# A change to a kernel

A Trainium2 kernel in raw Bass. Each change is traced through the code before it is run; then its result is given, and at the end why.

## The inputs

From the reference program:

~~~python
kernel_name = 'mk_recurrent_d2_jaxref_r8_7bb7ac'
~~~

The reference program's inputs, by name, type and shape:

~~~text
L0_attn_x: float32 [2, 1024, 128]
L0_attn_Wqkv: float32 [128, 384]
L0_attn_bqkv: float32 [384]
L0_attn_Wproj: float32 [128, 128]
L0_attn_bproj: float32 [128]
L0_ffn_norm_gamma: float32 [128]
L0_ffn_slot_norm_gamma: float32 [128]
L0_ffn_slot_embeds: float32 [8, 64, 128]
L0_ffn_w1: float32 [8, 128, 512]
L0_ffn_b1: float32 [8, 512]
L0_ffn_w2: float32 [8, 512, 128]
L0_ffn_b2: float32 [8, 128]
L1_attn_w_qkv: float32 [384, 128]
L1_attn_b_qkv: float32 [384]
L1_attn_w_out: float32 [128, 128]
L1_attn_b_out: float32 [128]
L1_ffn_wg: float32 [128, 16]
L1_ffn_bg: float32 [16]
L1_ffn_w1: float32 [16, 128, 32]
L1_ffn_b1: float32 [16, 32]
L1_ffn_w2: float32 [16, 32, 128]
L1_ffn_b2: float32 [16, 128]
L1_ffn_gamma: float32 [128]
L1_ffn_beta: float32 [128]
~~~

## The kernel

This version passes the check below. Parts that the changes do not touch are left out, as marked.

~~~python
from contextlib import ExitStack
import concourse.bass as bass
import numpy as np
from concourse import mybir
F32 = mybir.dt.float32
BF16 = mybir.dt.bfloat16
I32 = mybir.dt.int32
ALU = mybir.AluOpType
ACT = mybir.ActivationFunctionType
AX = mybir.AxisListType
P = 128
B, T, E = 2, 1024, 128
NT = B * T // P
TB = T // P
H, D = 16, 8
HG = 4
# ... lines 17 to 30 left out
BANK = 512
LN_EPS = 1e-5
NE0, SL0, HID0 = 8, 64, 512
NB0 = NE0 * SL0 // P
HC0 = HID0 // P
NE1, F1 = 16, 32
FC1 = NE1 * F1 // P
CAP = T // 2
QC = 4
QW = T // QC
ROUNDS = 15
ROUTES = 4
BURST_END = (("hid", NE0 - 1), ("hid1", 1, FC1 - 1), ("hid1", 2, FC1 - 1), ("hid1", 3, FC1 - 1))
UNITS, STEP = [], []
for half in range(2):
    first = 4 * half
# ... lines 47 to 56 left out
NU = len(UNITS)
RING = NU // 3
# ... lines 59 to 65 left out
def place(step, head, j):
    first, count = STEP[step][0], STEP[step][1]
    for u in range(first, first + count):
        for piece in UNITS[u]:
            if piece[0] == j and piece[1] == head:
                return u, piece
# ... lines 72 to 95 stand in the diff
    "xr": (0, "", (("POOL", 3.7),)), "vg": (0, "", (("POOL", 0.46),)), "add": (0, "", (("POOL", 2.6),)),
    "store": (0, "", (("SP", 4.0),)), "ldmax": (0, "", (("SP", 1.3),)), "ldexp": (0, "", (("SP", 4.0),)),
# ... lines 98 to 100 left out
def cost(what):
    kind, arg = what[0], what[1:]
# ... lines 103 to 105 left out
    if kind == "exp":
        return COLUMN * BANK, "A", (("ACT", 0.54),)
    if kind == "pv":
        return COLUMN4 * sum(place(arg[1], 0, j)[1][3] for j in STEP[arg[1]][3]), "", ()
# ... lines 110 to 116 stand in the diff
    L, c = (arg + (0, 0))[:2]
# ... lines 118 to 134 stand in the diff
        return [({"left": "high", "middle": "left", "low": "middle"}[kind],) + arg]
# ... lines 136 to 144 stand in the diff
        return [("emb",)]
    if kind == "lt":
        return [("xrT", 2 * (L // NB0) + 1), ("xrT", 2 * (L // NB0)), ("embT",)] + ([("disp", L - 2, 1)] if L >= 2 else [])
# ... lines 148 to 158 stand in the diff
        return [("hid", 2 * L + 1)]
# ... lines 160 to 182 stand in the diff
        return [("routes", ROUTES - 1)]
    if kind == "count":
        return [("total", L - 1)] if L else [("rT",)]
    if kind == "total":
        return [("count", L)]
    if kind == "limit":
        return [("total", ROUNDS - 1)]
# ... lines 190 to 202 stand in the diff
    if kind == "ldexp":
        return [("ldmax", n)] + ([("exp", n - 2, NU - 1)] if n >= 2 else [])
# ... lines 205 to 212 left out
    if kind == "exp":
        unit = n * NU + u - RING
# ... lines 215 to 236 left out
    if kind == "res":
        return [("add", 1, L)]
    return []
def streams():
# ... lines 241 to 266 stand in the diff
    made.append([("shift", n) for n in groups])
    made.append([("exp", n, u) for n in groups for u in range(NU)])
    made.append([("mask", n, s) for n in groups for s in range(NS) if STEP[s][4]])
# ... lines 270 to 277 left out
def schedule():
    rows = streams()
    price, tail, users, follows = {}, {}, {}, {}
    for row in rows:
        for k, what in enumerate(row):
# ... lines 283 to 287 left out
        pe, ring, takers = price[what]
        return pe + sum(us + HOP for _, us in takers) + (LAND if takers and takers[0][0] == "SP" or what[0] == "shift" else 0.0)
    def behind(what):
        pe, ring, takers = price[what]
# ... lines 292 to 294 left out
        return max(ends, default=0.0)
    stack = list(price)
    while stack:
        what = stack[-1]
# ... lines 299 to 305 left out
    clock = dict.fromkeys(ENGINES, 0.0)
    size = {"A": 3, "D": 2}
    rings = {"A": [0.0] * 3, "D": [0.0] * 2}
# ... lines 309 to 315 stand in the diff
            what = row[-1]
            kind = what[0]
            if burst and kind != burst and (kind == "exp" or kind in GELU or kind in ("silu", "es", "lt", "lg")):
# ... lines 319 to 333 stand in the diff
        kind = what[0]
        pe, ring, takers = price[what]
# ... lines 336 to 340 left out
        for engine, us in takers:
# ... lines 342 to 347 left out
        if kind in GELU:
# ... lines 349 to 351 left out
CELL, UNIT, NTH = {}, {}, {}
for what in ORDER:
    if cost(what)[1] == "A":
        CELL[what] = len(CELL)
    elif cost(what)[1] == "D":
        UNIT[what] = len(UNIT)
    NTH[what] = 1 + sum(w[0] == what[0] for w in NTH)
def summed(n, step):
    return n * NS + step + 1
def refine(eng, own, src, guess, work):
    for _ in range(3):
        own.link(eng.tensor_tensor(work, guess, guess, ALU.mult))
        own.link(eng.tensor_tensor(work, work, src, ALU.mult))
        own.link(eng.tensor_scalar(work, work, -0.5, 1.5, ALU.mult, ALU.add))
        own.link(eng.tensor_tensor(guess, guess, work, ALU.mult))
def normalise(eng, src, dst, mv, scale, tiles):
    for t in tiles:
        last = eng.tensor_scalar(dst[:, t, :], src[:, t, :], mv[:, t, 0:1], scale[:, t:t + 1], ALU.subtract, ALU.mult)
    return last
# ... lines 371 to 373 left out
    def link(self, ins):
        self.n += 1
        ins.then_inc(self.sem, 1)
        self.eng.wait_ge(self.sem, self.n)
# ... lines 378 to 380 left out
def block_kernel(nc, a, out):
    ctx = ExitStack()
    with ctx:
        def sb(name, shape, dt=F32):
            return ctx.enter_context(nc.sbuf_tensor(name, shape, dt))
        def sem(name):
            return ctx.enter_context(nc.semaphore(name))
# ... lines 388 to 390 left out
        xn = sb("xn", [P, NT, E])
        xnT = sb("xnT", [P, NT * P])
        rot = sb("rot", [P, 2, T])
        gate = sb("gate", [P, NT, E])
        ident = sb("ident", [P, P])
        identb = sb("identb", [P, P], BF16)
        maskq = sb("maskq", [P, P], BF16)
        stat = sb("stat", [P, 7, 16])
        root = sb("root", [P, 2, 3, NT])
        eroot = sb("eroot", [P, 3, NB0])
        mv = sb("mv", [P, NT, 2])
# ... lines 402 to 404 left out
        wqk = sb("wqk", [P, 2, E])
        wv = sb("wv", [P, E])
        wp = sb("wp", [P, E])
        bqk = sb("bqk", [P, 2])
        bv = sb("bv", [P, 2])
        bpb = sb("bpb", [P, E])
        rope = sb("rope", [P, 2, 2, BANK])
# ... lines 412 to 421 left out
        attT = sb("attT", [P, 2, BANK])
# ... lines 423 to 425 left out
        top = sb("top", [P, 2, HG, TB])
        shift = sb("shift", [P, 2, HG, TB], BF16)
# ... lines 428 to 435 left out
        F = sb("F", [P, 9984])
        xr = F[:, 0:2048].rearrange("p (t e) -> p t e", t=NT)
        dispT = F[:, 2048:4096].rearrange("p (r t) -> p r t", r=2)
        disp = F[:, 4096:6144].rearrange("p (r i c) -> p r i c", r=2, i=TB)
        slotsT = F[:, 6144:7168].rearrange("p (b c) -> p b c", b=B)
# ... lines 441 to 443 left out
        eo = F[:, 8704:9728].rearrange("p (b k d) -> p b k d", b=B, k=NB0)
# ... lines 445 to 448 left out
        combT = F[:, 2048:4096].rearrange("p (r k c) -> p r k c", r=4, k=NB0)
        rw1 = F[:, 0:512]
        rw2 = F[:, 512:1024].rearrange("p (f d) -> p f d", f=FC1)
        spread = F[:, 1024:3072].bitcast(BF16).rearrange("p (q b f c) -> p q b f c", q=QC, b=B, f=FC1)
        rb2 = F[:, 3072:4096].rearrange("p (q b d) -> p q b d", q=QC, b=B)
        gam1 = F[:, 4096:4224]
        bet1 = F[:, 4224:4352]
        blocksum = F[:, 4352:4480]
        before = F[:, 4480:4608]
        bgb = F[:, 4608:4624]
        wg = F[:, 4624:4640]
# ... lines 460 to 464 left out
        taken = F[:, 5176:5432]
        takenb = F[:, 5432:5560].bitcast(BF16)
        hit, greater, equal, prefix, nought = (F[:, 5560 + 256 * n:5816 + 256 * n] for n in range(5))
        sc = [w.rearrange("p (t e) -> p t e", t=NT) for w in (taken, hit, greater, equal, prefix, nought)]
        rhid = F[:, 5560:9656].rearrange("p (s t) -> p s t", s=2 * FC1)
        ps = ctx.enter_context(nc.psum_tensor("ps", [P, 8, BANK], F32))
        def bank(n):
            return ps[:, n, :]
        def quarter(n, k):
            return ps[:, n, P * k:P * k + P]
# ... lines 475 to 477 left out
        s_ident, s_masks, s_rot = sem("identity_in"), sem("masks_in"), sem("rotation_in")
# ... lines 479 to 483 left out
        s_units_full = sem("units_full")
        s_units_read = [sem(f"units_read{s}") for s in range(2)]
        s_cells_full, s_cells_read = sem("cells_full"), sem("cells_read")
        s_stat, s_norm, s_xr = sem("row_moments"), sem("normed"), sem("soft_xr")
        s_embstat, s_emb = sem("slot_moments"), sem("soft_emb")
        s_summed, s_high, s_left, s_middle, s_low = (sem(w) for w in ("summed", "high", "less_high", "middle", "low"))
# ... lines 490 to 495 left out
        s_colmax, s_colsum, s_diag, s_rowmax, s_rsum = sem("column_max"), sem("column_sum"), sem("column_scaled"), sem("row_max"), sem("row_scale")
        s_silu = sem("gate_ready")
        s_logit, s_es, s_route, s_count = sem("logits"), sem("logit_exps"), sem("route"), sem("count")
        s_limit, s_taken, s_lnstat, s_ln = sem("limit"), sem("taken"), sem("z_moments"), sem("z_scaled")
# ... lines 500 to 503 left out
        def _(sp):
# ... lines 505 to 514 left out
            for what in ORDER:
# ... lines 516 to 549 left out
                elif kind == "shift":
                    n, = arg
                    sp.wait_ge(s_cells_read, CELL[what] + 1)
                    for part in range(2):
                        sp.dma_start(qop[KR + part:KR + part + 1, n % 2, :, :],
                                     shiftT[HG * TB * part:HG * TB * part + HG * TB, :]).then_inc(s_shift_in[n % 2], 16)
# ... lines 556 to 568 stand in the diff
                elif kind == "ldwB":
                    last = UNIT["proj", 0, 3]
                    sp.wait_ge(s_units_read[last % 2], last // 2 + 1)
# ... lines 572 to 578 stand in the diff
                        sp.dma_start(dst, a[name]).then_inc(s_f1, 16)
                elif kind == "res":
                    c, = arg
                    b, half = divmod(c, 2)
# ... lines 583 to 587 left out
        def _(pool):
# ... lines 589 to 593 left out
            for what in ORDER:
# ... lines 595 to 601 stand in the diff
                    L, c, n = arg
                    pool.wait_ge(s_summed, NTH["sum", L, c, n])
                    pool.wait_ge(s_high, NTH["high", L, c, n])
                    pool.tensor_tensor(rope[:, 0, n, :], rope[:, 0, n, :], third[:, c % 2, n, 0, :],
                                       ALU.subtract).then_inc(s_left, 1)
                elif kind == "low":
                    L, c, n = arg
                    pool.wait_ge(s_left, NTH["left", L, c, n])
# ... lines 610 to 621 stand in the diff
                    for k in range(NB0):
                        last = pool.tensor_scalar(semb[:, k, :], semb[:, k, :], eroot[:, 1, k:k + 1], None, ALU.mult)
                    own.link(last)
                    pool.tensor_tensor(semb, semb, gam0[:, 1:2, :].to_broadcast([P, NB0, E]), ALU.mult).then_inc(s_emb, 1)
                elif kind == "xr":
# ... lines 627 to 633 stand in the diff
                    pool.tensor_tensor(xr[:, four, :], xr[:, four, :], gam0[:, 0:1, :].to_broadcast([P, 4, E]),
                                       ALU.mult).then_inc(s_xr, 1)
# ... lines 636 to 642 left out
                elif kind == "mask":
                    n, step = arg
                    first, number = STEP[step][0], STEP[step][1]
                    slot = first % RING
# ... lines 647 to 667 left out
                elif kind == "add":
                    L, c = arg
                    four = slice(4 * c, 4 * c + 4)
                    unit = UNIT["proj", L, c]
# ... lines 672 to 675 left out
                elif kind == "diag":
                    u, = arg
                    pool.wait_ge(s_colsum, NTH["diag", u])
# ... lines 679 to 691 stand in the diff
                                    (identb, "identb", s_masks), (maskq, "maskq", s_masks),
                                    (wp, "wp0", s_wB), (bpb, "bpb0", s_wB), (bv, "bv", s_bv)):
                act.dma_start(dst[:], a[name]).then_inc(done, 16)
            for what in ORDER:
                kind, arg = what[0], what[1:]
                at = 4 + CELL.get(what, 0) % 3
# ... lines 698 to 728 left out
                elif kind == "disp":
                    u, half = arg
                    act.wait_ge(s_cells_full, CELL[what] + 1)
                    act.activation(disp[:, u % 2, 4 * half:4 * half + 4, :].rearrange("p i c -> p (i c)"), bank(at), ACT.Copy
# ... lines 733 to 740 stand in the diff
                    act.wait_ge(s_cells_full, CELL[what] + 1)
                    if e >= 4:
                        act.wait_ge(s_units_full, UNIT["eo", (e - 4) // 2] + 1)
# ... lines 744 to 746 left out
                elif kind == "lg":
# ... lines 748 to 753 left out
                    last.then_inc(s_units_read[pair // 2], 1)
                elif kind == "ct":
                    t, = arg
# ... lines 757 to 775 stand in the diff
                    c = arg[1]
                    act.wait_ge(s_cells_full, CELL[what] + 1)
                    act.wait_ge(s_bv, 16)
                    act.activation(attT[:, c % 2, :], bank(at), ACT.Identity, bias=bv[:, arg[0]:arg[0] + 1]).then_inc(s_cells_read, 1)
                elif kind == "es":
                    act.wait_ge(s_logit, 1)
                    act.activation(sc[1], sc[0], ACT.Exp).then_inc(s_es, 1)
                elif kind == "hid1":
# ... lines 784 to 790 stand in the diff
                    n, u = arg
                    act.wait_ge(s_cells_full, CELL[what] + 1)
# ... lines 793 to 814 left out
        def _(dve):
# ... lines 816 to 860 left out
            for what in ORDER:
                kind, arg = what[0], what[1:]
                unit = UNIT.get(what, 0)
                pair = 2 * (unit % 2)
                if kind == "stat":
                    L, c = arg
                    kinds, four = slice(0, 1 if L else 2), slice(4 * c, 4 * c + 4)
# ... lines 868 to 873 left out
                    if L == 0:
                        own.link(dve.reciprocal(root[:, 1, 0, four], root[:, 0, 0, four]))
# ... lines 876 to 901 stand in the diff
                        dve.memset(kop[64:KM, r], 1.0).then_inc(s_ones, 1)
# ... lines 903 to 943 left out
                elif kind == "heads":
                    L, b = arg
                    n = NG * L + GB * b + GB - 1
# ... lines 947 to 961 stand in the diff
                    routes(arg[0])
                elif kind == "rT":
                    dve.wait_ge(s_units_full, unit + 1)
# ... lines 965 to 994 left out
                elif kind == "offs":
                    dve.wait_ge(s_units_full, unit + 1)
                    dve.tensor_scalar(need[:, :], bank(pair)[:, 0:1], -1.0, float(CAP), ALU.mult, ALU.add
                                      ).then_inc(s_units_read[pair // 2], 1)
                    dve.wait_ge(s_units_read[pair // 2], unit // 2 + 1)
                    own.link(dve.scalar_tensor_tensor(equal, prefix, need[:, :], equal, ALU.is_le, ALU.mult))
# ... lines 1001 to 1016 stand in the diff
                elif kind == "max":
# ... lines 1018 to 1022 left out
                    dst = maxes[:, heads:heads + 2]
                    if pattern < 4:
                        src, dst = both, dst[:, :, 4 + pattern, 0]
                    elif pattern < 6:
                        i = 2 + 4 * (pattern - 4)
                        src, dst = both.rearrange("p h (n c) -> p h n c", n=2), dst[:, :, i:i + 2, 1]
# ... lines 1029 to 1041 left out
        def _(pe):
            def mm(out_, lhsT, rhs, first=True, last=True):
                return pe.matmul(out_, lhsT, rhs, start=first, stop=last)
            for what in ORDER:
                kind, arg = what[0], what[1:]
                cell, unit = CELL.get(what, 0), UNIT.get(what, 0)
                at, pair = 4 + cell % 3, 2 * (unit % 2)
                if what in CELL:
                    wait(pe, s_cells_read, cell - 2)
                if what in UNIT:
                    wait(pe, s_units_read[unit % 2], unit // 2)
# ... lines 1053 to 1059 stand in the diff
                elif kind == "v":
                    L, c = arg
                    pe.wait_ge(s_cells_read, CELL["xT", L, c] + 1)
                    pe.wait_ge(s_wA, 48 * (L + 1))
                    for k in range(4):
                        t = 4 * c + k
# ... lines 1066 to 1077 stand in the diff
                    for k in range(4):
# ... lines 1079 to 1084 stand in the diff
                    last.then_inc(s_cells_full, 1)
                elif kind == "lt":
# ... lines 1087 to 1091 left out
                elif kind == "disp":
                    u, half = arg
                    pe.wait_ge(s_diag, NTH["diag", u])
                    for k in range(4):
                        i = 4 * half + k
# ... lines 1097 to 1110 stand in the diff
                    last.then_inc(s_cells_full, 1)
                elif kind == "eo":
                    k, = arg
                    pe.wait_ge(s_cells_read, CELL["hid", 2 * k + 1] + 1)
                    for b in range(B):
                        for c in range(HC0):
                            for e in (2 * k, 2 * k + 1):
                                low = SL0 * (e % 2)
# ... lines 1119 to 1129 left out
                elif kind == "ct":
                    t, = arg
                    exped = UNIT["lg", t // 2]
                    pe.wait_ge(s_units_read[exped % 2], exped // 2 + 1)
                    for k in range(NB0):
# ... lines 1135 to 1149 stand in the diff
                    pe.wait_ge(s_heads, NTH["heads", L, c // 2])
# ... lines 1151 to 1154 left out
                elif kind == "proj":
                    L, c = arg
                    pe.wait_ge(s_wB, 32 * (L + 1))
                    pe.wait_ge(s_cells_read, CELL["attT", L, c] + 1)
                    for k in range(4):
# ... lines 1160 to 1169 stand in the diff
                    flat = two_banks(pair).rearrange("p n c -> p (n c)")
                    for i in range(TB):
# ... lines 1172 to 1181 left out
                elif kind == "hid1":
# ... lines 1183 to 1185 left out
                    mm(bank(at), rw1[:, P * f:P * f + P], xnT[:, BANK * c:BANK * c + BANK], True, False)
                    for j in range(2):
# ... lines 1188 to 1202 stand in the diff
                    pe.wait_ge(s_mload[r], 32 * (n // 2 + 1))
                    pe.wait_ge(s_masks, 32)
# ... lines 1205 to 1264 left out
    row = np.arange(P)
# ... lines 1266 to 1270 left out
    unit = np.arange(P)
# ... lines 1272 to 1275 left out
    unit = 1 << np.arange(2 * ROUNDS - 2, -1, -2)
# ... lines 1277 to 1281 left out
    for L in range(2):
# ... lines 1283 to 1307 left out
    rb2 = np.zeros((QC, B, NE1, QC, B, E), np.float32)
# ... lines 1309 to 1328 left out
~~~

## The check

Each version is built for the chip and then run in the instruction-level simulator with its race detector on. The run must end, and the outputs must be finite and agree with the reference within bounds. A version can fail by a data race, a semaphore race, a deadlock, NaN or inf, wrong values, a read of memory that it has not written, or a refusal by the build. The simulator fills memory that was never written with NaN and refuses most reads of bytes that still belong to an earlier tile.

## Change 1, to the kernel above

~~~diff
--- before.py
+++ after.py
@@ -72,24 +72,24 @@
 def summed_steps(unit):
     n, u = divmod(unit, NU)
     return n * NS + next(k for k in range(NS) if u < STEP[k][0] + STEP[k][1]) + 1
-HOP, TILING, COLUMN, COLUMN4, LAND = 0.2, 0.1, 0.000425, 0.0017, 4.0
+HOP, TILING, COLUMN, COLUMN4, LAND, SLACK = 0.2, 0.1, 0.000425, 0.0017, 4.0, 0.0
 ENGINES = ("PE", "ACT", "DVE", "POOL", "SP")
 GELU = ("hid", "hid1")
 COST = {
-    "xT": (0.46, "A", (("ACT", 0.6),)), "v": (0.9, "A", (("ACT", 0.6),)), "qk": (1.75, "D", (("DVE", 4.5),)),
+    "xT": (0.46, "A", (("ACT", 0.6),)), "v": (0.9, "A", (("ACT", 0.6),)), "qk": (0.88, "D", (("DVE", 2.25),)),
     "xrT": (0.46, "A", (("ACT", 0.6),)), "embT": (0.46, "A", (("ACT", 0.6),)),
     "lt": (1.75, "D", (("DVE", 1.25), ("ACT", 1.3))), "disp": (0.46, "A", (("ACT", 0.6),)),
-    "slot": (1.88, "A", (("ACT", 0.3),)), "hid": (1.04, "A", (("ACT", 1.5),)), "eo": (1.7, "D", (("DVE", 0.43),)),
+    "slot": (0.92, "A", (("ACT", 0.25),)), "hid": (1.04, "A", (("ACT", 1.5),)), "eo": (1.7, "D", (("DVE", 0.43),)),
     "lg": (1.72, "D", (("DVE", 1.25), ("ACT", 1.8))), "ct": (0.49, "A", (("ACT", 0.6),)),
-    "mix": (3.68, "A", (("ACT", 1.5),)), "attT": (0.5, "A", (("ACT", 0.6),)), "proj": (0.95, "D", (("DVE", 0.7),)),
-    "wg": (3.5, "D", (("DVE", 1.7),)), "rT": (0.9, "D", (("DVE", 1.7),)), "total": (0.25, "D", (("DVE", 0.9),)),
+    "mix": (0.92, "A", (("ACT", 0.37),)), "attT": (0.5, "A", (("ACT", 0.6),)), "proj": (0.95, "D", (("DVE", 0.7),)),
+    "wg": (0.9, "D", (("DVE", 0.3),)), "logit": (0, "", (("DVE", 0.9),)), "rT": (0.9, "D", (("DVE", 1.7),)), "total": (0.25, "D", (("DVE", 0.9),)),
     "offs": (0.5, "D", (("DVE", 1.7),)), "hid1": (1.08, "A", (("ACT", 0.7),)),
-    "z": (4.47, "D", (("DVE", 0.7),)), "shift": (0.15, "A", (("ACT", 0.3),)), "out": (0.48, "A", (("ACT", 0.3),)),
+    "z": (1.12, "D", (("DVE", 0.3),)), "shift": (0.15, "A", (("ACT", 0.3),)), "out": (0.48, "A", (("ACT", 0.3),)),
     "stat": (0, "", (("DVE", 2.8),)), "embstat": (0, "", (("DVE", 9.5),)),
     "emb": (0, "", (("POOL", 6.0),)),
     "diag": (0, "", (("DVE", 0.2), ("POOL", 2.0))), "rs": (0, "", (("DVE", 0.2),)), "heads": (0, "", (("DVE", 1.0), ("POOL", 2.0))),
     "routes": (0, "", (("DVE", 2.3),)), "count": (0, "", (("DVE", 1.7),)), "limit": (0, "", (("DVE", 2.2),)),
-    "lnstat": (0, "", (("DVE", 2.8),)), "ln": (0, "", (("POOL", 8.2),)), "top": (0, "", (("DVE", 0.3), ("POOL", 0.5))),
+    "lnstat": (0, "", (("DVE", 2.8),)), "lnroot": (0, "", (("POOL", 2.4),)), "ln": (0, "", (("POOL", 1.6),)), "top": (0, "", (("DVE", 0.3), ("POOL", 0.5))),
     "high": (0, "", (("ACT", 0.63),)), "middle": (0, "", (("ACT", 0.63),)), "silu": (0, "", (("ACT", 3.7),)),
     "es": (0, "", (("ACT", 0.4),)), "pvout": (0, "", (("ACT", 0.6),)),
     "sum": (0, "", (("POOL", 1.27),)), "left": (0, "", (("POOL", 1.16),)), "low": (0, "", (("POOL", 1.16),)),
@@ -110,7 +110,9 @@
     if kind == "mask":
         return 0, "", (("POOL", 0.16 * STEP[arg[1]][1] * len(STEP[arg[1]][4])),)
     if kind == "norm":
-        return 0, "", (("POOL", 5.5) if arg[0] else ("DVE", 4.0),)
+        return 0, "", (("POOL", 0.8) if arg[0] else ("DVE", 0.42),)
+    if kind == "root":
+        return 0, "", (("POOL", 2.4) if arg[0] else ("DVE", 2.3),)
     return COST[kind]
 def needs(what):
     kind, arg = what[0], what[1:]
@@ -118,17 +120,19 @@
     n, u = L, c
     if kind == "stat":
         return [("add", 0, c)] if L else []
+    if kind == "root":
+        return [("stat", L, c)]
     if kind == "norm":
-        return [("stat", L, c)]
+        return [("root", L, c)]
     if kind == "xT":
-        return [("norm", L, c)]
+        return [("norm", L, c, 3)]
     if kind == "v":
         return [("xT", L, c)] + ([("vg", 4 * (c // 2) + 3), ("ldwA",)] if L else [])
     if kind == "qk":
         before = (L, c - 1) if c else (L - 1, 3)
-        return [("v", L, c)] + ([("low",) + before + (n,) for n in range(2)] if before[0] >= 0 else [])
+        return [("v", L, c)] + ([("low",) + before + (arg[2],)] if before[0] >= 0 else [])
     if kind == "sum":
-        return [("qk", L, c)]
+        return [("qk",) + arg]
     if kind == "high":
         return [("sum",) + arg] + ([("store", L, c - 2)] if c >= 2 else [("store", 0, c + 2)] if L else [])
     if kind in ("left", "middle", "low"):
@@ -136,9 +140,11 @@
     if kind == "store":
         return [("low", L, c, 0), ("low", L, c, 1)]
     if kind == "xr":
-        return [("norm", 0, L)]
+        return [("norm", 0, L, 3)]
     if kind == "xrT":
-        return [("xr", L), ("qk", 0, L)]
+        return [("xr", L), ("qk", 0, L, 1)]
+    if kind == "embstat":
+        return [("norm", 0, 1, 3)]
     if kind == "emb":
         return [("embstat",)]
     if kind == "embT":
@@ -148,11 +154,11 @@
     if kind == "diag":
         return [("lt", L)] + ([("disp", L - 2, 1)] if L >= 2 else [])
     if kind == "disp":
-        return [("diag", L)] + ([("slot", L - 2)] if L >= 2 else [])
+        return [("diag", L)] + ([("slot", L - 2, 1)] if L >= 2 else [])
     if kind == "slot":
         return [("disp", L, 1)]
     if kind == "ldw":
-        return [("slot", B * NB0 - 1)] + ([("eo", (L - 4) // 2)] if L >= 4 else [])
+        return [("slot", B * NB0 - 1, 1)] + ([("eo", (L - 4) // 2)] if L >= 4 else [])
     if kind == "hid":
         return [("ldw", L)] + ([("eo", (L - 4) // 2)] if L >= 4 else [])
     if kind == "eo":
@@ -160,23 +166,25 @@
     if kind == "lg":
         return [("eo", NB0 - 1)] + ([("ct", 2 * L - 3)] if L >= 2 else [])
     if kind == "ct":
-        return [("lg", L // 2)] + ([("mix", L // 4 - 1)] if L >= 4 else [])
+        return [("lg", L // 2)] + ([("mix", L - 4)] if L >= 4 else [])
     if kind == "rs":
         return [("lg", 2 * L + 1)]
     if kind == "mix":
-        return [("rs", L), ("ct", 4 * L + 3)]
+        return [("rs", L // 4), ("ct", L)]
     if kind == "silu":
-        return [("ln", 2 * c), ("ln", 2 * c + 1)] if L else [("mix", 2 * c + 1)]
+        return [("ln", 2 * c, 3), ("ln", 2 * c + 1, 3)] if L else [("mix", TB * c + TB - 1)]
     if kind == "ldwA":
-        return [("qk", 0, 3)]
+        return [("qk", 0, 3, 1)]
     if kind == "ldwB":
         return [("proj", 0, 3)]
     if kind == "ldf1":
-        return [("mix", 3)]
+        return [("mix", NT - 1)]
     if kind == "wg":
-        return [("xT", 1, c) for c in range(4)] + [("ldf1",)]
+        return [("xT", 1, L), ("ldf1",)]
+    if kind == "logit":
+        return [("wg", 3)]
     if kind == "es":
-        return [("wg",)]
+        return [("logit",)]
     if kind == "routes":
         return [("routes", L - 1)] if L else [("es",)]
     if kind == "rT":
@@ -190,13 +198,15 @@
     if kind == "offs":
         return [("limit",)]
     if kind == "hid1":
-        return [("offs",)] + ([("z", L - 2)] if L >= 2 else [])
+        return [("offs",)] + ([("z", L - 2, 3)] if L >= 2 else [])
     if kind == "z":
         return [("hid1", L, FC1 - 1)]
     if kind == "lnstat":
-        return [("z", L)]
+        return [("z", L, 3)]
+    if kind == "lnroot":
+        return [("lnstat", L)]
     if kind == "ln":
-        return [("lnstat", L)]
+        return [("lnroot", L)]
     if kind == "ldmax":
         return [("store", n // NG, 2 * (n // GB % 2) + 1), ("store", n // NG, 2 * (n // GB % 2))] + (
             [("max", n - 2, NM - 1)] if n >= 2 else [])
@@ -241,26 +251,29 @@
     made = []
     for L in range(2):
         for c in range(4):
-            made.append([("stat", L, c), ("norm", L, c), ("xT", L, c), ("v", L, c), ("qk", L, c)])
+            made.append([("stat", L, c), ("root", L, c)] + [("norm", L, c, k) for k in range(4)] + [
+                ("xT", L, c), ("v", L, c), ("qk", L, c, 0), ("qk", L, c, 1)])
             made += [[(kind, L, c, n) for kind in ("sum", "high", "left", "middle", "low")] for n in range(2)]
         made.append([("store", L, c) for c in range(4)])
     made += [[("xr", c), ("xrT", c)] for c in range(4)]
     made.append([("embstat",), ("emb",), ("embT",)])
     made.append([("lt", u) for u in range(B * NB0)])
     made.append([("diag", u) for u in range(B * NB0)])
-    made.append([w for u in range(B * NB0) for w in (("disp", u, 0), ("disp", u, 1), ("slot", u))])
+    made.append([w for u in range(B * NB0) for w in (("disp", u, 0), ("disp", u, 1), ("slot", u, 0), ("slot", u, 1))])
     made.append([("ldw", e) for e in range(NE0)])
     made.append([("hid", e) for e in range(NE0)])
     made.append([("eo", k) for k in range(NB0)])
     made.append([("lg", p) for p in range(NT // 2)])
     made.append([("ct", t) for t in range(NT)])
-    made.append([w for m in range(4) for w in (("rs", m), ("mix", m))])
+    made.append([("rs", m) for m in range(4)])
+    made.append([("mix", t) for t in range(NT)])
     made.append([("silu", L, b) for L in range(2) for b in range(B)])
     made += [[("ldwA",)], [("ldwB",)], [("ldf1",)]]
-    made.append([("wg",), ("es",)] + [("routes", n) for n in range(ROUTES)] + [("rT",)] + [
+    made.append([("wg", c) for c in range(4)] + [("logit",), ("es",)] + [("routes", n) for n in range(ROUTES)] + [("rT",)] + [
         w for k in range(ROUNDS) for w in (("count", k), ("total", k))] + [("limit",), ("offs",)])
     made.append([("hid1", c, f) for c in range(4) for f in range(FC1)])
-    made += [[("z", c), ("lnstat", c), ("ln", c)] for c in range(4)]
+    made.append([("z", c, k) for c in range(4) for k in range(4)])
+    made += [[("lnstat", c), ("lnroot", c)] + [("ln", c, k) for k in range(4)] for c in range(4)]
     groups = range(2 * NG)
     made += [[("ldmax", n) for n in groups], [("ldexp", n) for n in groups], [("vg", n) for n in groups]]
     made.append([w for n in groups for w in [("max", n, u) for u in range(NM)] + [("top", n)]])
@@ -309,7 +322,7 @@
     waiting = [row[::-1] for row in rows]
     tiling, burst = None, None
     while any(waiting):
-        ready, placed = [], None
+        ready = []
         for row in waiting:
             if not row or any(w not in done for w in needs(row[-1])):
                 continue
@@ -319,15 +332,19 @@
                 continue
             pe, ring, takers = price[what]
             at = max([done[w] + HOP for w in needs(what)], default=0.0)
-            if not pe and at <= max(clock["PE"], clock[takers[0][0]]):
-                placed = (at, what, row)
-                break
             if ring:
                 at = max(at, rings[ring][-size[ring]] + HOP)
             ready.append((at, what, row))
-        if placed is None:
-            now = [r for r in ready if r[0] <= clock["PE"] and price[r[1]][0]]
-            placed = max(now, key=lambda r: tail[r[1]]) if now else min(ready, key=lambda r: (r[0], -tail[r[1]]))
+        now = [r for r in ready if r[0] <= clock["PE"]]
+        idle = [r for r in now if not price[r[1]][0] and clock[price[r[1]][2][0][0]] <= clock["PE"] + SLACK]
+        turn = max(now, key=lambda r: tail[r[1]], default=None)
+        fed = [r for r in now if price[r[1]][0]]
+        if idle:
+            placed = max(idle, key=lambda r: tail[r[1]])
+        elif turn:
+            placed = turn if not fed or not price[turn[1]][0] else max(fed, key=lambda r: tail[r[1]])
+        else:
+            placed = min(ready, key=lambda r: (r[0], -tail[r[1]]))
         at, what, row = placed
         row.pop()
         order.append(what)
@@ -556,13 +573,13 @@
                 elif kind == "ldw":
                     e, = arg
                     if e < 4:
-                        sp.wait_ge(s_cells_full, CELL["slot", B * NB0 - 1] + 1)
+                        sp.wait_ge(s_cells_full, CELL["slot", B * NB0 - 1, 1] + 1)
                     else:
                         sp.wait_ge(s_units_full, UNIT["eo", (e - 4) // 2] + 1)
                     sp.dma_start(w1s[:, e % 4, :], a["w1_0"][:, e, :]).then_inc(s_we[e % 4], 16)
                     sp.dma_start(w2s[:, e % 4], a["w2_0"][:, e]).then_inc(s_we[e % 4], 16)
                 elif kind == "ldwA":
-                    last = UNIT["qk", 0, 3]
+                    last = UNIT["qk", 0, 3, 1]
                     sp.wait_ge(s_units_read[last % 2], last // 2 + 1)
                     for dst, name in ((wqk, "wqk1"), (wv, "wv1"), (bqk, "bqk1")):
                         sp.dma_start(dst[:], a[name]).then_inc(s_wA, 16)
@@ -572,7 +589,7 @@
                     for dst, name in ((wp, "wp1"), (bpb, "bpb1")):
                         sp.dma_start(dst[:], a[name]).then_inc(s_wB, 16)
                 elif kind == "ldf1":
-                    sp.wait_ge(s_cells_read, CELL["mix", 3] + 1)
+                    sp.wait_ge(s_cells_read, CELL["mix", NT - 1] + 1)
                     for dst, name in ((wg, "wg"), (bgb, "bgb"), (rw1, "rw1"), (rw2, "rw2"), (rb1, "rb1"), (rb2, "rb2"),
                                       (gam1, "gam1"), (bet1, "bet1"), (blocksum, "blocksum"), (before, "before"),
                                       (rank, "rank"), (steps, "steps"), (spread, "spread")):
@@ -595,7 +612,7 @@
                 kind, arg = what[0], what[1:]
                 if kind == "sum":
                     L, c, n = arg
-                    unit = UNIT["qk", L, c]
+                    unit = UNIT["qk", L, c, n]
                     pool.wait_ge(s_units_read[unit % 2], unit // 2 + 1)
                     pool.tensor_tensor(rope[:, 0, n, :], rope[:, 0, n, :], rope[:, 1, n, :], ALU.add).then_inc(s_summed, 1)
                 elif kind == "left":
@@ -610,12 +627,13 @@
                     pool.wait_ge(s_middle, NTH["middle", L, c, n])
                     pool.tensor_tensor(third[:, c % 2, n, 2, :], rope[:, 0, n, :], third[:, c % 2, n, 1, :],
                                        ALU.subtract).then_inc(s_low, 1)
+                elif kind == "root" and arg[0]:
+                    L, c = arg
+                    pool.wait_ge(s_stat, NTH["stat", L, c])
+                    refine(pool, own, *(root[:, 0, n, 4 * c:4 * c + 4] for n in range(3)))
                 elif kind == "norm" and arg[0]:
-                    L, c = arg
-                    four = slice(4 * c, 4 * c + 4)
-                    pool.wait_ge(s_stat, NTH["stat", L, c])
-                    refine(pool, own, *(root[:, 0, n, four] for n in range(3)))
-                    normalise(pool, x, xn, mv, root[:, 0, 1, :], range(4 * c, 4 * c + 4)).then_inc(s_norm, 1)
+                    L, c, k = arg
+                    normalise(pool, x, xn, mv, root[:, 0, 1, :], range(4 * c + k, 4 * c + k + 1)).then_inc(s_norm, 1)
                 elif kind == "emb":
                     pool.wait_ge(s_embstat, 1)
                     refine(pool, own, *(eroot[:, n, :] for n in range(3)))
@@ -627,7 +645,7 @@
                     c, = arg
                     four = slice(4 * c, 4 * c + 4)
                     pool.wait_ge(s_f0, 48)
-                    pool.wait_ge(s_norm, NTH["norm", 0, c])
+                    pool.wait_ge(s_norm, NTH["norm", 0, c, 3])
                     for t in range(4 * c, 4 * c + 4):
                         last = pool.tensor_scalar(xr[:, t, :], xn[:, t, :], root[:, 1, 1, t:t + 1], None, ALU.mult)
                     own.link(last)
@@ -679,13 +697,15 @@
                     pool.tensor_scalar(dispT[:, u % 2, :], dispT[:, u % 2, :], stat[:, 3, u:u + 1], None, ALU.mult
                                        ).then_inc(s_diag, 1)
                 elif kind == "ln":
+                    c, k = arg
+                    t = 4 * c + k
+                    own.link(normalise(pool, gate, gate, mv, root[:, 0, 1, :], range(t, t + 1)))
+                    own.link(pool.tensor_tensor(gate[:, t, :], gate[:, t, :], gam1, ALU.mult))
+                    pool.tensor_tensor(gate[:, t, :], gate[:, t, :], bet1, ALU.add).then_inc(s_ln, 1)
+                elif kind == "lnroot":
                     c, = arg
-                    four = gate[:, 4 * c:4 * c + 4, :]
                     pool.wait_ge(s_lnstat, NTH["lnstat", c])
                     refine(pool, own, *(root[:, 0, n, 4 * c:4 * c + 4] for n in range(3)))
-                    own.link(normalise(pool, gate, gate, mv, root[:, 0, 1, :], range(4 * c, 4 * c + 4)))
-                    own.link(pool.tensor_tensor(four, four, gam1.unsqueeze(1).to_broadcast([P, 4, E]), ALU.mult))
-                    pool.tensor_tensor(four, four, bet1.unsqueeze(1).to_broadcast([P, 4, E]), ALU.add).then_inc(s_ln, 1)
         @block.scalar
         def _(act):
             for dst, name, done in ((ident, "ident", s_ident), (wqk, "wqk0", s_wA), (wv, "wv0", s_wA), (bqk, "bqk0", s_wA),
@@ -733,8 +753,9 @@
                                    ).then_inc(s_cells_read, 1)
                 elif kind == "slot":
                     b, k = divmod(arg[0], NB0)
+                    first = P * k + SL0 * arg[1]
                     act.wait_ge(s_cells_full, CELL[what] + 1)
-                    act.activation(slotsT[:, b, P * k:P * k + P], quarter(at, 0), ACT.Copy).then_inc(s_cells_read, 1)
+                    act.activation(slotsT[:, b, first:first + SL0], bank(at)[:, 0:SL0], ACT.Copy).then_inc(s_cells_read, 1)
                 elif kind == "hid":
                     e, = arg
                     act.wait_ge(s_f0, 48)
@@ -757,19 +778,16 @@
                     act.wait_ge(s_cells_full, CELL[what] + 1)
                     act.activation(combT[:, t % 4].rearrange("p k c -> p (k c)"), bank(at), ACT.Copy).then_inc(s_cells_read, 1)
                 elif kind == "mix":
-                    m, = arg
-                    act.wait_ge(s_rsum, NTH["rs", m])
+                    t, = arg
+                    act.wait_ge(s_rsum, NTH["rs", t // 4])
                     act.wait_ge(s_cells_full, CELL[what] + 1)
-                    for k in range(4):
-                        t = 4 * m + k
-                        last = act.activation(gate[:, t, :], quarter(at, k), ACT.Copy, scale=stat[:, 4, t:t + 1])
-                    last.then_inc(s_cells_read, 1)
+                    act.activation(gate[:, t, :], quarter(at, 0), ACT.Copy, scale=stat[:, 4, t:t + 1]).then_inc(s_cells_read, 1)
                 elif kind == "silu":
                     L, b = arg
                     if L:
-                        act.wait_ge(s_ln, max(NTH["ln", 2 * b], NTH["ln", 2 * b + 1]))
+                        act.wait_ge(s_ln, max(NTH["ln", 2 * b, 3], NTH["ln", 2 * b + 1, 3]))
                     else:
-                        act.wait_ge(s_cells_read, CELL["mix", 2 * b + 1] + 1)
+                        act.wait_ge(s_cells_read, CELL["mix", TB * b + TB - 1] + 1)
                     eight = gate[:, TB * b:TB * b + TB, :]
                     act.activation(eight, eight, ACT.Silu).then_inc(s_silu, 1)
                 elif kind == "attT":
@@ -784,7 +802,7 @@
                     c, f = arg
                     act.wait_ge(s_cells_full, CELL[what] + 1)
                     if c >= 2:
-                        act.wait_ge(s_units_full, UNIT["z", c - 2] + 1)
+                        act.wait_ge(s_units_full, UNIT["z", c - 2, 3] + 1)
                     act.activation(rhid[:, FC1 * (c % 2) + f, :], bank(at), ACT.Gelu, bias=rb1[:, f:f + 1]
                                    ).then_inc(s_cells_read, 1)
                 elif kind == "exp":
@@ -876,26 +894,26 @@
                         own.link(dve.tensor_tensor(root[:, 1, 0, four], root[:, 1, 0, four], mv[:, four, 1], ALU.mult))
                         own.link(dve.tensor_scalar(root[:, 1, 0, four], root[:, 1, 0, four], 1e-24 / E, None, ALU.max))
                     guess(root[:, kinds, 1, four], root[:, kinds, 0, four]).then_inc(s_stat, 1)
-                elif kind == "norm" and arg[0] == 0:
+                elif kind == "root" and arg[0] == 0:
                     L, c = arg
                     four = slice(4 * c, 4 * c + 4)
                     dve.wait_ge(s_stat, NTH["stat", L, c])
                     refine(dve, own, *(root[:, :, n, four] for n in range(3)))
-                    normalise(dve, x, xn, mv, root[:, 0, 1, :], range(4 * c, 4 * c + 4)).then_inc(s_norm, 1)
+                elif kind == "norm" and arg[0] == 0:
+                    L, c, k = arg
+                    normalise(dve, x, xn, mv, root[:, 0, 1, :], range(4 * c + k, 4 * c + k + 1)).then_inc(s_norm, 1)
                 elif kind == "qk":
-                    L, c = arg
+                    L, c, n = arg
                     dve.wait_ge(s_units_full, unit + 1)
                     dve.wait_ge(s_rot, 16)
+                    if L or c:
+                        dve.wait_ge(s_low, NTH[("low", L, c - 1, n) if c else ("low", 0, 3, n)])
                     half = P // 2
                     span = slice(BANK * (c % 2), BANK * (c % 2) + BANK)
-                    for n in range(2):
-                        if L or c:
-                            dve.wait_ge(s_low, NTH[("low", L, c - 1, n) if c else ("low", 0, 3, n)])
-                        dve.scalar_tensor_tensor(rope[:, 0, n, :], bank(pair + n), bqk[:, n:n + 1], rot[:, 0, span],
-                                                 ALU.add, ALU.mult)
-                        for src, dst in ((slice(half, P), slice(0, half)), (slice(0, half), slice(half, P))):
-                            last = dve.scalar_tensor_tensor(rope[dst, 1, n, :], ps[src, pair + n, :], bqk[src, n:n + 1],
-                                                            rot[src, 1, span], ALU.add, ALU.mult)
+                    dve.scalar_tensor_tensor(rope[:, 0, n, :], bank(pair), bqk[:, n:n + 1], rot[:, 0, span], ALU.add, ALU.mult)
+                    for src, dst in ((slice(half, P), slice(0, half)), (slice(0, half), slice(half, P))):
+                        last = dve.scalar_tensor_tensor(rope[dst, 1, n, :], ps[src, pair, :], bqk[src, n:n + 1],
+                                                        rot[src, 1, span], ALU.add, ALU.mult)
                     last.then_inc(s_units_read[pair // 2], 1)
                 elif kind == "embstat":
                     for r in range(2):
@@ -947,15 +965,17 @@
                     dve.wait_ge(s_cells_read, CELL["out", n, 1] + 1)
                     dve.reciprocal(rden[:, :, :, :], raw[:, :, :, :, D]).then_inc(s_rden, 1)
                 elif kind == "wg":
-                    logit, row = sc[0], stat[:, 6, :]
-                    wide = [P, NT, NE1]
+                    c, = arg
                     dve.wait_ge(s_units_full, unit + 1)
-                    ins = dve.tensor_tensor(logit, bank(pair)[:, 0:NT * NE1].rearrange("p (t e) -> p t e", t=NT),
-                                            bgb.unsqueeze(1).to_broadcast(wide), ALU.add)
-                    ins.then_inc(s_units_read[pair // 2], 1)
-                    dve.wait_ge(s_units_read[pair // 2], unit // 2 + 1)
-                    own.link(dve.tensor_reduce(row, logit, AX.X, ALU.max))
-                    dve.tensor_tensor(logit, logit, row.unsqueeze(2).to_broadcast(wide), ALU.subtract).then_inc(s_logit, 1)
+                    dve.tensor_tensor(sc[0][:, 4 * c:4 * c + 4, :], bank(pair)[:, 0:4 * NE1].rearrange("p (t e) -> p t e", t=4),
+                                      bgb.unsqueeze(1).to_broadcast([P, 4, NE1]), ALU.add).then_inc(s_units_read[pair // 2], 1)
+                elif kind == "logit":
+                    row = stat[:, 6, :]
+                    for c in range(4):
+                        made = UNIT["wg", c]
+                        dve.wait_ge(s_units_read[made % 2], made // 2 + 1)
+                    own.link(dve.tensor_reduce(row, sc[0], AX.X, ALU.max))
+                    dve.tensor_tensor(sc[0], sc[0], row.unsqueeze(2).to_broadcast([P, NT, NE1]), ALU.subtract).then_inc(s_logit, 1)
                 elif kind == "routes":
                     if arg[0] == 0:
                         dve.wait_ge(s_es, 1)
@@ -1001,16 +1021,15 @@
                     own.link(dve.tensor_tensor(taken, greater, equal, ALU.add))
                     dve.tensor_scalar(takenb, taken, -1.0, None, ALU.add).then_inc(s_taken, 1)
                 elif kind == "z":
-                    c, = arg
+                    t = 4 * arg[0] + arg[1]
                     dve.wait_ge(s_units_full, unit + 1)
-                    dve.tensor_tensor(gate[:, 4 * c:4 * c + 4, :], xn[:, 4 * c:4 * c + 4, :],
-                                      bank(pair).rearrange("p (t e) -> p t e", t=4), ALU.add
-                                      ).then_inc(s_units_read[pair // 2], 1)
+                    dve.tensor_tensor(gate[:, t, :], xn[:, t, :], quarter(pair, 0), ALU.add).then_inc(s_units_read[pair // 2], 1)
                 elif kind == "lnstat":
                     c, = arg
-                    made = UNIT["z", c]
                     four = slice(4 * c, 4 * c + 4)
-                    dve.wait_ge(s_units_read[made % 2], made // 2 + 1)
+                    for k in range(4):
+                        made = UNIT["z", c, k]
+                        dve.wait_ge(s_units_read[made % 2], made // 2 + 1)
                     moments(gate, bnst, mv, range(4 * c, 4 * c + 4))
                     own.link(dve.tensor_scalar(root[:, 0, 0, four], mv[:, four, 1], LN_EPS, None, ALU.add))
                     guess(root[:, 0, 1, four], root[:, 0, 0, four]).then_inc(s_lnstat, 1)
@@ -1053,7 +1072,7 @@
                 if kind == "xT":
                     L, c = arg
                     pe.wait_ge(s_ident, 16)
-                    pe.wait_ge(s_norm, NTH["norm", L, c])
+                    pe.wait_ge(s_norm, NTH["norm", L, c, 3])
                     for k in range(4):
                         last = pe.transpose(quarter(at, k), xn[:, 4 * c + k, :], ident[:, :])
                     last.then_inc(s_cells_full, 1)
@@ -1066,12 +1085,10 @@
                         last = mm(quarter(at, k), xnT[:, P * t:P * t + P], wv[:, :])
                     last.then_inc(s_cells_full, 1)
                 elif kind == "qk":
-                    L, c = arg
+                    L, c, n = arg
                     pe.wait_ge(s_cells_read, CELL["xT", L, c] + 1)
                     pe.wait_ge(s_wA, 48 * (L + 1))
-                    for n in range(2):
-                        last = mm(bank(pair + n), wqk[:, n, :], xnT[:, BANK * c:BANK * c + BANK])
-                    last.then_inc(s_units_full, 1)
+                    mm(bank(pair), wqk[:, n, :], xnT[:, BANK * c:BANK * c + BANK]).then_inc(s_units_full, 1)
                 elif kind == "xrT":
                     c, = arg
                     pe.wait_ge(s_xr, NTH["xr", c])
@@ -1079,6 +1096,7 @@
                         last = pe.transpose(quarter(at, k), xr[:, 4 * c + k, :], ident[:, :])
                     last.then_inc(s_cells_full, 1)
                 elif kind == "embT":
+                    pe.wait_ge(s_ident, 16)
                     pe.wait_ge(s_emb, 1)
                     for k in range(NB0):
                         last = pe.transpose(quarter(at, k), semb[:, k, :], ident[:, :])
@@ -1097,14 +1115,15 @@
                         last = pe.transpose(quarter(at, k), dispT[:, u % 2, P * i:P * i + P], ident[:, :])
                     last.then_inc(s_cells_full, 1)
                 elif kind == "slot":
-                    u, = arg
+                    u, half = arg
                     pe.wait_ge(s_cells_read, CELL["disp", u, 1] + 1)
                     for i in range(TB):
-                        last = mm(quarter(at, 0), xr[:, u // NB0 * TB + i, :], disp[:, u % 2, i, :], i == 0, i == TB - 1)
+                        last = mm(bank(at)[:, 0:SL0], xr[:, u // NB0 * TB + i, :], disp[:, u % 2, i, SL0 * half:SL0 * half + SL0],
+                                  i == 0, i == TB - 1)
                     last.then_inc(s_cells_full, 1)
                 elif kind == "hid":
                     e, = arg
-                    pe.wait_ge(s_cells_read, CELL["slot", B * NB0 - 1] + 1)
+                    pe.wait_ge(s_cells_read, CELL["slot", B * NB0 - 1, 1] + 1)
                     pe.wait_ge(s_we[e % 4], 32 * (e // 4 + 1))
                     for c in range(HC0):
                         last = mm(quarter(at, c), w1s[:, e % 4, P * c:P * c + P], slotsT[:, :, SL0 * e:SL0 * e + SL0])
@@ -1135,15 +1154,13 @@
                         last = pe.transpose(quarter(at, k), comb[:, t // 2 % 2, t % 2, P * k:P * k + P], ident[:, :])
                     last.then_inc(s_cells_full, 1)
                 elif kind == "mix":
-                    m, = arg
+                    t, = arg
                     for k in range(NB0):
                         made = UNIT["eo", k]
                         pe.wait_ge(s_units_read[made % 2], made // 2 + 1)
-                    pe.wait_ge(s_cells_read, CELL["ct", 4 * m + 3] + 1)
-                    for j in range(4):
-                        t = 4 * m + j
-                        for k in range(NB0):
-                            last = mm(quarter(at, j), combT[:, t % 4, k, :], eo[:, t // TB, k, :], k == 0, k == NB0 - 1)
+                    pe.wait_ge(s_cells_read, CELL["ct", t] + 1)
+                    for k in range(NB0):
+                        last = mm(quarter(at, 0), combT[:, t % 4, k, :], eo[:, t // TB, k, :], k == 0, k == NB0 - 1)
                     last.then_inc(s_cells_full, 1)
                 elif kind == "attT":
                     L, c = arg
@@ -1160,10 +1177,12 @@
                         last = mm(quarter(pair, k), attT[:, c % 2, P * k:P * k + P], wp[:, :])
                     last.then_inc(s_units_full, 1)
                 elif kind == "wg":
-                    pe.wait_ge(s_cells_read, max(CELL["xT", 1, c] for c in range(4)) + 1)
+                    c, = arg
+                    pe.wait_ge(s_cells_read, CELL["xT", 1, c] + 1)
                     pe.wait_ge(s_f1, 16 * 13)
-                    for t in range(NT):
-                        last = mm(bank(pair)[:, NE1 * t:NE1 * t + NE1], xnT[:, P * t:P * t + P], wg)
+                    for k in range(4):
+                        t = 4 * c + k
+                        last = mm(bank(pair)[:, NE1 * k:NE1 * k + NE1], xnT[:, P * t:P * t + P], wg)
                     last.then_inc(s_units_full, 1)
                 elif kind == "rT":
                     pe.wait_ge(s_route, 1)
@@ -1188,15 +1207,13 @@
                         last = mm(bank(at)[:, QW * j:QW * j + QW], spread[:, 2 * (c % 2) + j, c // 2, f, :], takenb, False, j == 1)
                     last.then_inc(s_cells_full, 1)
                 elif kind == "z":
-                    c, = arg
+                    c, k = arg
                     pe.wait_ge(s_cells_read, CELL["hid1", c, FC1 - 1] + 1)
-                    for k in range(4):
-                        b, i = divmod(4 * c + k, TB)
-                        for f in range(FC1):
-                            mm(quarter(pair, k), rhid[:, FC1 * (c % 2) + f, P * k:P * k + P], rw2[:, f, :], f == 0, False)
-                        q, half = divmod(i, 2)
-                        last = mm(quarter(pair, k), taken[:, P * half:P * half + P], rb2[:, q, b, :], False, True)
-                    last.then_inc(s_units_full, 1)
+                    b, i = divmod(4 * c + k, TB)
+                    for f in range(FC1):
+                        mm(quarter(pair, 0), rhid[:, FC1 * (c % 2) + f, P * k:P * k + P], rw2[:, f, :], f == 0, False)
+                    q, half = divmod(i, 2)
+                    mm(quarter(pair, 0), taken[:, P * half:P * half + P], rb2[:, q, b, :], False, True).then_inc(s_units_full, 1)
                 elif kind == "max":
                     n, u = arg
                     r, heads, pieces, diagonal = n % 2, (2 * (u % 2), 2 * (u % 2) + 1), PATTERN[u // 2], u // 2 >= 7
~~~

### Trace

1. The hunks in diff order.
 - Costs: prices, `SLACK`, new kinds `root`, `logit`, `lnroot`.
 - `needs`: dependencies on the split kinds (`norm` k, `qk` n, `slot` half, `mix` t, `wg` c, `z` k, `ln` k), and a new one for `embstat`.
 - `streams`: rows rewritten, `rs` split from `mix`. `schedule`: new choice rule.
 - SP: `ldw`, `ldwA`, `ldf1` waits.
 - Pool: `sum`, `root`, `norm`, `xr`, `lnroot`, `ln` on `root`, `mv`, `xn`, `gate`, `s_norm`, `s_ln`.
 - ACT: `slot` into `slotsT`, `mix` into `gate`, `silu` and `hid1` waits.
 - DVE: `root`, `norm`, `qk` on `rope`, `wg`, `logit` on `sc[0]`, `z`, `lnstat`.
 - PE: `xT`, `qk`, `embT`, `slot`, `hid`, `mix`, `wg`, `z` on banks 0 to 6.

2. Schedule. Every engine walks the same `ORDER`. Can a wait name something later in `ORDER`? Each new wait has a matching need: `xT` to `("norm", L, c, 3)`, `mix` to `("rs", L // 4)` and `("ct", L)`, `hid1` to `("z", L - 2, 3)`, `logit` to `("wg", 3)`. A row pops in sequence, so `norm` k=3 follows k=0..2. `turn` is None only when `now` is empty, and then `min(ready, ...)` is taken. The index `price[..][2][0][0]` for zero PE price replaces `takers[0][0]` under the same condition. Burst `hid` excludes only exp, lt, lg, silu, es, the other GELU kind; `hid` depends on `ldw` and `eo`. No cycle follows from the printed lines.

3. `root`/`norm`. L=0: DVE waits `s_stat`, runs `refine` with links, whose last link waits for the final product. Norms k=0..3 then read `root[:, 0, 1, t]` and `mv[:, t]`, t = 4c+k, each raising `s_norm`. Is the count right? `NTH` counts every `norm` in `ORDER`: if k=0 is the fifth, k=3 is at least the eighth, and PE waits for k=3's number. Another stat between root and norm touches another `four`. L=1 does this on Pool, with the `s_stat` wait in `root` ahead of it. DVE and Pool both raise `s_norm`. Could an L=1 increment stand in for an L=0 one? The mixture path to the gate needs every slot, hence every `xr` and every L=0 norm. The gate-to-add link is in left-out lines and its dependency is not altered here.

4. `qk`. DVE n waits `s_low` for `("low", L, c-1, n)` or `("low", 0, 3, n)`, then writes `rope[:, 0, n]` and `rope[:, 1, n]`. Last readers: `sum`, `high`, `left`, `middle`, `low` of the same n; `low` waits `s_middle`, which follows the rest. Now `qk(0,1,0)` may precede `qk(0,0,1)`; they share no rope half. PE writes only `bank(pair)`: unit 0 bank 0, unit 1 bank 2, unit 2 bank 0 after `s_units_read[0] >= 1`. Both shifted reads use `pair`, matching. `sum` waits for its own unit n.

5. `ldwA` waits for `qk(0,3,1)`'s unit only. Are earlier users of `wqk` and `bqk` finished? `qk(0,3,1)` needs `low(0,2,1)`, hence `qk(0,2,1)`, back to c=0; `qk(0,3,0)` is ahead in the row. Their DVE work precedes in that FIFO, and `v(0,3)` precedes on PE. L=1 waits `s_wA` at 96. `xrT(c)` likewise follows both `qk` halves and `v` on PE.

6. `slot`. u=0: half 0 gives `disp[.., 0:64]` to `slotsT[:, 0, 0:64]`, half 1 gives 64:128. u=7: b=1, k=3, half 1 ends at 3*128+128=512. Each is one group of eight matmuls in one bank. Can disp of u=2 overwrite parity 0 while PE reads it? `disp(2)` needs `slot(0,1)`, so ACT earlier waited that cell's `s_cells_full`. `hid` and `ldw` wait for (7,1), the last of the row.

7. `mix`. t=0 reads `combT[:, 0]` after the `ct` 0 cell is read; output `quarter(at, 0)` to `gate[:, 0, :]` with `stat[:, 4, 0]` after rs 0. t=4: `ct(4)` rewrites slot 0 and needs `mix(0)`; ACT meets `mix(0)` first and waits for its matmuls. t=15: rs 3, slot 3, `eo[:, 1]`. `silu(0,0)` waits for mix 7, `silu(0,1)` for mix 15, on a counter raised in row order. `ldf1` waits for mix 15, after which `combT` and `xr` have no readers left.

8. `wg` and `logit`. PE c waits xT(1,c) and 208 on `s_f1`; columns 16k. DVE writes `sc[0][:, 4c:4c+4, :]`, the shape [P,4,16] on both inputs. `bgb` arrives through PE's `s_f1` wait, carried by `s_units_full`. Does the reduce read unlanded bytes? `logit` waits `made // 2 + 1` on each of the four units, so the adds have completed, which matters because the Trainium skill (VectorE, the DRAIN section) says a same-engine read after write needs a semaphore. The reduce is linked before the subtraction; `es` waits `s_logit`. All 256 columns are written. Later increments of either parity wait for these units through PE, so the threshold keeps its meaning.

9. `z`. PE (c,k) waits hid1(c, 3) and fills `quarter(pair, 0)` as one group: four `rw2` terms, then `taken` with `rb2`. t=15: b=1, i=7, q=3, half 1, as the old arithmetic. `rhid` parity 0 at c=2 waits for `("z", 0, 3)`, after k=0..2 in PE order, which the Trainium skill (TensorE, packing section) supports: MATMULs start and end in program order. The old gate readers are behind the chain xT(1,*) to wg to offs to hid1. `lnstat` waits for all four units.

10. `lnroot` and `ln`. Pool waits `s_lnstat` in `lnroot`, refines with links, then `ln` reads `root` and `mv` for t. Its three operations on `gate[:, t, :]` are linked in turn. `gam1` and `bet1` are [P,128], equal to the tile, in SBUF, legal for Pool. `silu(1,b)` waits for the larger count of (2b,3) and (2b+1,3). Does `lnstat` overwrite `mv` while Pool norm(1,c) reads? The wg chain orders it after all four norms.

11. `embT` gains a wait on `s_ident`; `embstat` is only moved later, after norm(0,1,3). Both are satisfiable.

12. Left-out lines, such as `store`'s wait and any other use of the renamed keys, cannot be decided. Nothing printed opens a fault. The riskiest new access is qk n rewriting `rope[:, :, n]` while the other half is still in flight, closed by `dve.wait_ge(s_low, NTH[...])` per n. Next is the `combT` reuse, closed by `("mix", L - 4)` with ACT's `s_cells_full` wait. The forecast is a pass, with the remaining risk in unseen lines.

Verdict before the run: it passes the check (chance of passing: 85 in 100).

### Result

The version passed the check.

## Why change 1 passed

A near version failed with a data race:

~~~text
RaceCondition: Single-core race (core 0)
READ(ident) without proper synchronization with prior op WRITE(ident) that updates identity_in to 16, but this READ only waited on identity_in >= 0. The prior op is SDMA packets on HWDGE queue of Activation (qActDynamicHW) engines 0,1,2,3,4,5,6,7,8,9,10,11,12,13,14,15 (#0 on engine 0).
Prior Instruction I-1360 : ACT DMACopy out=[dt.float32@ident_set:[[128, 128], [1, 128]]] in=[dt.float32@in_ident_set:[[128, 128], [1, 128]]] queue=qActDynamicHW mode=Copy oob_is_err=True cce_op=AluOpType.bypass single_packet=False ant_dge_precooked=True  update:S[identity_in]+=16
[cut]
~~~

From that version to this one:

~~~diff
--- before.py
+++ after.py
@@ -144,4 +144,6 @@
     if kind == "xrT":
         return [("xr", L), ("qk", 0, L, 1)]
+    if kind == "embstat":
+        return [("norm", 0, 1, 3)]
     if kind == "emb":
         return [("embstat",)]
@@ -1095,4 +1097,5 @@
                     last.then_inc(s_cells_full, 1)
                 elif kind == "embT":
+                    pe.wait_ge(s_ident, 16)
                     pe.wait_ge(s_emb, 1)
                     for k in range(NB0):
~~~

The place that could most easily have broken is the split of the long rows under a new choice rule in `schedule()`. It can change which PE transpose comes first, and `ident` arrives by an ACT-queue DMA counted on `s_ident`. In the near version `embstat` had no need and `embT` waited only on `s_emb`, which says nothing about that DMA. The message reports a read of `ident` that waited only on `identity_in >= 0`, against the DMA that raises it to 16. It does not name the reader; `embT` is likely, since `xT` has its own `pe.wait_ge(s_ident, 16)` and `xrT` needs `qk`, which follows `xT`.

`pe.wait_ge(s_ident, 16)` in `embT` closes the pair wherever `embT` falls in `ORDER`. The need `("norm", 0, 1, 3)` moves `embstat` later. Neither edit was run alone.

The deciding rule is the checker's, as the message has it: the read needs proper synchronization with the prior write, such as a wait on the writer's semaphore, its own or carried from another engine as for `bgb` in step 8. The Trainium skill's DMA page agrees that only the full 16 means all data has landed. The original kernel has no printed ident wait in `embT`; there an `xT` ahead of it on PE likely covered it, though the order is not printed.

On a chip. No chip run of this version is shown, and a pass in the simulator leaves that open.

The trace in hindsight. The forecast was right. Step 11 touched the deciding line but only called it "satisfiable"; it never asked whether `embT` could be the first PE reader of `ident`, so the real risk went unexplained. Step 2 is false in "under the same condition": the old test was `at <= max(clock["PE"], clock[takers[0][0]])`, while the new one requires `r[0] <= clock["PE"]` and the taker's clock at most `clock["PE"] + SLACK`. That change can reorder `ORDER`. The recounts in steps 3 to 10 hold, such as 208 on `s_f1`, the slot columns ending at 512 and `hid1` index 3. Steps 3 and 12 rested on left-out lines. The pass settles those doubts for the checker on this schedule only.

To carry over. When a change alters the order in which operations are issued, check each reader of a DMA-loaded constant for its own wait on that load, since an earlier reader's wait on the same engine protects it only while that reader stays first.
